# A change to a kernel

A Trainium2 kernel in raw Bass. Each change is traced through the code before it is run; then its result is given, and at the end why.

## The inputs

From the reference program:

~~~python
kernel_name = 'mk_prb_d1_jaxref_r8_69f707'
~~~

The reference program's inputs, by name, type and shape:

~~~text
L0_attn_x: float32 [16, 256, 128]
L0_attn_W: float32 [128, 128]
L0_attn_b: float32 [128]
L0_ffn_gate_w: float32 [8, 128]
L0_ffn_expert_bias: float32 [8]
L0_ffn_w_up: float32 [8, 176, 128]
L0_ffn_w_down: float32 [8, 128, 176]
L0_ffn_shared_w_up: float32 [176, 128]
L0_ffn_shared_w_down: float32 [128, 176]
~~~

## The kernel

This version passes the check below. Parts that the changes do not touch are left out, as marked.

~~~python
from contextlib import ExitStack
import concourse.bass as bass
from concourse import mybir
ALU = mybir.AluOpType
ACT = mybir.ActivationFunctionType
F32 = mybir.dt.float32
BF16 = mybir.dt.bfloat16
I32 = mybir.dt.int32
U32 = mybir.dt.uint32
P = 128
D = 128
S = 256
E = 8
HID = 176
TAIL = HID - P
NH = E * HID
KT = NH // P
Q = 2
TILES = 4
CH = TILES * P
LN_EPS = 1e-5
ATT_EPS = 1e-7
W_AT, REST_AT, B_AT, EB_AT, EARLY = 0, D, D + 64, D + 65, D + 65 + E
SUP_AT, SDOWN_AT, STAIL_AT, LATE = 0, P, P + D, P + D + D
def moe_attention_kernel(nc, x, early, late, up, down, out):
    NCH = x.shape[0]
    with ExitStack() as ctx:
        def sb(name, shape, dt=F32):
            return ctx.enter_context(nc.sbuf_tensor(name, shape, dt))
        def ps(name, shape, dt=F32):
            return ctx.enter_context(nc.psum_tensor(name, shape, dt))
        def sem(name):
            return ctx.enter_context(nc.semaphore(name))
# ... lines 34 to 48 left out
        inv_dist = sb("inv_dist", [P, 2 * P])
        decay = sb("decay", [P, 4 * P])
        minus_half = sb("minus_half", [P, TILES])
        eps = sb("eps", [P, 1])
        std = sb("std", [P, TILES])
        unused = sb("unused", [P, 2])
        x_sb = sb("x_sb", [P, NCH, TILES, D])
        stats = sb("stats", [P, 2, TILES, 6])
        meanvar = sb("meanvar", [P, 2, TILES, 2])
        var_eps = sb("var_eps", [P, TILES])
        neg_mean = sb("neg_mean", [P, 2, TILES])
        rstd = sb("rstd", [P, 2, TILES])
        xn = sb("xn", [P, NCH, TILES, D + 2])
        xnT = sb("xnT", [P, 4, CH])
        xnTb = sb("xnTb", [P, 4, CH], BF16)
        projT = sb("projT", [P, 2, CH])
        weighted = sb("weighted", [P, 2, Q, 2 * S])
        probs = sb("probs", [P, 2, Q, 2 * S])
        rowsum = sb("rowsum", [P, Q, 2])
        rownorm = sb("rownorm", [P, Q, 2])
        scaled = sb("scaled", [P, 2, 2, D])
        resid = sb("resid", [P, 2, TILES, D])
        final = sb("final", [P, NCH, TILES, D])
        gate_sign = sb("gate_sign", [P, 1])
        expneg = sb("expneg", [P, S])
        onep = sb("onep", [P, TILES, E])
        scores = sb("scores", [P, TILES, E])
        biased = sb("biased", [P, TILES, 2 * E])
        top8 = sb("top8", [P, TILES, E])
        pair = sb("pair", [P, TILES, E])
        marked = sb("marked", [P, TILES, 2 * E])
# ... lines 80 to 83 left out
        hiddenT = sb("hiddenT", [P, 2, TILES, KT, P], BF16)
        srelu = sb("srelu", [P, 2, CH])
        shidden = sb("shidden", [P, 2, CH])
        rest_relu = sb("rest_relu", [P, 2, S])
        rest_hidden = sb("rest_hidden", [P, 4, S])
        h_ps = ps("h_ps", [P, 3 * CH])
        dots_ps = ps("dots", [P, CH])
        small = ps("small", [P, CH])
        side = ps("side", [P, CH])
        out_ps = ps("out_ps", [P, 2 * CH])
        x_loaded = [sem(f"x_loaded{c}") for c in range(NCH)]
        x_first = [sem(f"x_first{h}") for h in range(2)]
        eps_set, std_made, first_rstd = sem("eps_set"), sem("std_made"), sem("first_rstd")
        decay_turned, decay_copied = sem("decay_turned"), sem("decay_copied")
        early_loaded, late_loaded = sem("early_loaded"), sem("late_loaded")
        up_cast, down_cast = sem("up_cast"), sem("down_cast")
        ident_step, ident_made = sem("ident_step"), sem("ident_made")
        iotas_made, ones_set, halves_set = sem("iotas_made"), sem("ones_set"), sem("halves_set")
        fillers_set, decay_step, inverse_made, decay_made = (
            sem("fillers_set"), sem("decay_step"), sem("inverse_made"), sem("decay_made"))
        stats_step, stats_ready, rstd_step, rstd_ready, xn_ready = (
            sem("stats_step"), sem("stats_ready"), sem("rstd_step"), sem("rstd_ready"), sem("xn_ready"))
        first_xn_ready, fourth_xn_ready = sem("first_xn_ready"), sem("fourth_xn_ready")
        first_half_made, first_half_taken = sem("first_half_made"), sem("first_half_taken")
        xT_made, xT_taken, xTb_ready = sem("xT_made"), sem("xT_taken"), sem("xTb_ready")
        top_found, pair_set, marks_set, hot_step = sem("top_found"), sem("pair_set"), sem("marks_set"), sem("hot_step")
        sign_step, sign_set = sem("sign_step"), sem("sign_set")
        rest_made, logits_taken, rest_taken, rest_squared = (
            sem("rest_made"), sem("logits_taken"), sem("rest_taken"), sem("rest_squared"))
        expT_made, expT_taken = sem("expT_made"), sem("expT_taken")
        proj_made, proj_taken = sem("proj_made"), sem("proj_taken")
        dots_made, dots_taken = sem("dots_made"), sem("dots_taken")
        tanh_done, exp_done, masked = sem("tanh_done"), sem("exp_done"), sem("masked")
        attn_made, attn_step, attn_taken = sem("attn_made"), sem("attn_step"), sem("attn_taken")
        attn_scaled, first_resid = sem("attn_scaled"), sem("first_resid")
        pool_squared = sem("pool_squared")
        second_scaled, second_resid = sem("second_scaled"), sem("second_resid")
        topk_step, gates_ready = sem("topk_step"), sem("gates_ready")
        h_made, h_taken, squared = sem("h_made"), sem("h_taken"), sem("squared")
        half_made, half_taken, half_squared = sem("half_made"), sem("half_taken"), sem("half_squared")
        ident_narrowed, turned, turned_taken = (
            sem("ident_narrowed"), sem("turned"), [sem(f"turned_taken{part}") for part in range(3)])
        hT_loaded = [[sem(f"hT_loaded{par}{t}") for t in range(TILES)] for par in range(2)]
        first_proj_made, first_proj_taken = sem("first_proj_made"), sem("first_proj_taken")
        second_xn_ready = sem("second_xn_ready")
        sup_made, sup_taken, sup_squared = sem("sup_made"), sem("sup_taken"), sem("sup_squared")
        out_made, sdown_made, final_ready, stored = sem("out_made"), sem("sdown_made"), sem("final_ready"), sem("stored")
        WARM = 10
        HALF = NH // 2
        PARTS = ((0, 4), (4, 8), (8, KT))
        K = 2
        MARK = 2.0 ** 127
        def wait(engine, s, value):
            if value > 0:
                engine.wait_ge(s, value)
        def exp_bank(c):
            return small[:, S:2 * S] if c else out_ps[:, CH:CH + S]
        def proj_bank(c):
            return small if c > 1 else side
        def attend_bank(c, q):
            return out_ps[:, CH:2 * CH] if c == 0 and q == 1 else side[:, :]
        LAST = NCH - 1
        def shared_bank(c):
            if c == 0:
                return out_ps[:, 0:CH]
            return (small if c == LAST else side)[:, :]
        def dots_bank(c, q):
            return out_ps[:, CH:2 * CH] if c == 0 and q == 1 else dots_ps[:, :]
        def out_bank(h):
            return out_ps[:, h * CH:h * CH + 2 * P]
        def out_at(c, t):
            if c == LAST and t == TILES - 1:
                return dots_ps[:, 0:P]
            return out_bank(t // 2)[:, (t % 2) * P:(t % 2 + 1) * P]
        def scores_at(c):
            if c > 0:
                return scores[:, :, :]
            return out_ps[:, 0:TILES * E].rearrange("p (t e) -> p t e", t=TILES)
        def turn_at(part):
            return h_ps[:, part * CH:(part + 1) * CH].bitcast(BF16)
        def squares(c, t):
            return TILES * c + t + 1 - (c > 0)
        def xns(c, t):
            return TILES * (c - 1) + t + 1 - 2 * (c > 1)
        def hT_count(c):
            return 16 * (c // 2 + 1)
        block = ctx.enter_context(nc.Block())
        @block.sync
        def _(sp):
            def load_x(c):
                sp.dma_start(x_sb[:, c, :, :].rearrange("p t d -> p (t d)"), x[c, :, :]).then_inc(x_loaded[c], 16)
            def turn(c, t):
                if c == 0 and t == TILES - 1:
                    sp.wait_ge(pool_squared, 1)
                else:
                    sp.wait_ge(squared, squares(c, t))
                wait(sp, out_made, TILES * (c - 2) + t + 1)
                sp.dma_start_transpose(hiddenT[:, c % 2, t, :, :], hidden[:, t, :]).then_inc(hT_loaded[c % 2][t], 16)
            def store_last(h):
                sp.wait_ge(final_ready, 2 * LAST + h + 1)
                sp.dma_start(out[LAST, :, 2 * h * D:(2 * h + 2) * D],
                             final[:, LAST, 2 * h:2 * h + 2, :].rearrange("p t d -> p (t d)")).then_inc(stored, 16)
            def store_tile(t):
                sp.wait_ge(final_ready, 2 * LAST + TILES - t + 1)
                sp.dma_start(out[LAST, :, t * D:(t + 1) * D], final[:, LAST, t, :]).then_inc(stored, 16)
            def store(c):
                sp.wait_ge(final_ready, 2 * (c + 1))
                sp.dma_start(out[c, :, :], final[:, c, :, :].rearrange("p t d -> p (t d)")).then_inc(stored, 16)
            sp.dma_start(x_sb[:, 0, 0:2, :].rearrange("p t d -> p (t d)"), x[0, :, 0:2 * D]).then_inc(x_first[0], 16)
            load_x(1)
            load_x(2)
            sp.dma_start(late_sb[:, :], late).then_inc(late_loaded, 16)
            for c in range(3, NCH):
                load_x(c)
            for k in range(1, NCH):
                turn(k - 1, 0)
                turn(k - 1, 1)
                turn(k - 1, 2)
                if k >= 2:
                    store(k - 2)
                turn(k - 1, 3)
            for t in range(TILES - 1):
                turn(LAST, t)
            store(LAST - 1)
            store_last(0)
            store_tile(3)
            store_tile(2)
            sp.wait_ge(stored, 16 * (NCH + 2))
        @block.gpsimd
        def _(pool):
            g = nc.gpsimd
            g.iota(dist_i[:, 0:2 * P], pattern=[[1, 2 * P]], base=0, channel_multiplier=-1).then_inc(iotas_made, 1)
            g.memset(ident[:, :], 0.0).then_inc(ident_step, 1)
            pool.wait_ge(ident_step, 1)
            g.affine_select(out=ident[:, :], in_=ident[:, :], compare_op=ALU.not_equal, fill=1.0, base=0,
                            pattern=[[-1, P]], channel_multiplier=1).then_inc(ident_made, 1)
            g.memset(minus_half[:, :], -0.5).then_inc(halves_set, 1)
            def rsqrt(c):
                wait(pool, rstd_ready, c - 1)
                pool.wait_ge(stats_ready, c + 1)
                g.tensor_scalar(var_eps[:, :], meanvar[:, c % 2, :, 1], LN_EPS, 1.0, ALU.add, ALU.mult
                                ).then_inc(rstd_step, 1)
                g.tensor_scalar(neg_mean[:, c % 2, :], meanvar[:, c % 2, :, 0], -1.0, 0.0, ALU.mult, ALU.add
                                ).then_inc(rstd_step, 1)
                pool.wait_ge(rstd_step, 2 * c)
                if c == 1:
                    pool.wait_ge(halves_set, 1)
                if c == 2:
                    pool.wait_ge(first_xn_ready, TILES - 1)
                elif c == 3:
                    pool.wait_ge(second_xn_ready, 2)
                g.tensor_tensor(rstd[:, c % 2, :], var_eps[:, :], minus_half[:, :], ALU.pow).then_inc(rstd_ready, 1)
            def normalize(c, at=0, to=TILES):
                pool.wait_ge(rstd_ready, c)
                for t in range(at, to):
                    g.tensor_scalar(xn[:, c, t, 0:D], x_sb[:, c, t, :], neg_mean[:, c % 2, t:t + 1],
                                    rstd[:, c % 2, t:t + 1], ALU.add, ALU.mult).then_inc(xn_ready, 1)
            def normalize_fourth():
                t = TILES - 1
                pool.wait_ge(first_rstd, 1)
                g.tensor_scalar(xn[:, 0, t, 0:D], x_sb[:, 0, t, :], meanvar[:, 0, t, 0:1],
                                rstd[:, 0, t:t + 1], ALU.subtract, ALU.mult).then_inc(fourth_xn_ready, 1)
            def make_gates(c):
                pool.wait_ge(marks_set, c + 1)
                g.tensor_scalar(hot[:, :, :], marked[:, :, 0:E], MARK, None, ALU.is_equal).then_inc(hot_step, 1)
                pool.wait_ge(hot_step, c)
                wait(pool, h_taken, TILES * (c - 1))
                g.tensor_tensor(gates[:, c % 2, :, :], hot[:, :, :], scores[:, :, :], ALU.mult).then_inc(gates_ready, 1)
            def finish_decay():
                pool.wait_ge(inverse_made, 1)
                for at in (3, 0):
                    g.affine_select(out=decay[:, at * P:(at + 1) * P], in_=decay[:, 0:P],
                                    compare_op=ALU.not_equal, fill=0.0, base=0, pattern=[[-1, P]],
                                    channel_multiplier=1).then_inc(decay_made, 1)
            def narrow(c):
                pool.wait_ge(xT_taken, c + 1)
                if c == 0:
                    pool.wait_ge(first_half_taken, 1)
                wait(pool, h_made, TILES * (c - 3))
                g.tensor_copy(xnTb[:, c % 4, :], xnT[:, c % 4, :]).then_inc(xTb_ready, 1)
            def mask(c, q):
                pool.wait_ge(exp_done, Q * c + q + 1)
                own = probs[:, c % 2, q, :].rearrange("p (n s) -> p n s", s=P)[:, 0:4:3, :]
                g.affine_select(out=own, in_=own, compare_op=ALU.not_equal, fill=0.0, base=0,
                                pattern=[[0, 2], [-1, P]], channel_multiplier=1).then_inc(masked, 1)
            def square_shared(c):
                pool.wait_ge(sup_taken, c + 1)
                wait(pool, sdown_made, c - 1)
                g.tensor_tensor(shidden[:, c % 2, :], srelu[:, c % 2, :], srelu[:, c % 2, :], ALU.mult
                                ).then_inc(sup_squared, 1)
            def add_x(c):
                pool.wait_ge(attn_scaled, c + 1)
                wait(pool, final_ready, 2 * (c - 1))
                g.tensor_tensor(resid[:, c % 2, 0:2, :], scaled[:, c % 2, :, :], x_sb[:, c, 0:2, :], ALU.add
                                ).then_inc(first_resid, 1)
            def add_second_x():
                pool.wait_ge(second_scaled, 1)
                g.tensor_tensor(resid[:, 0, 2:4, :], scaled[:, 1, :, :], x_sb[:, 0, 2:4, :], ALU.add
                                ).then_inc(second_resid, 1)
            def square_rest(c):
                pool.wait_ge(rest_taken, c + 1)
                wait(pool, sdown_made, c - 3)
                g.tensor_tensor(rest_hidden[:, c % 4, :], rest_relu[:, c % 2, :], rest_relu[:, c % 2, :], ALU.mult
                                ).then_inc(rest_squared, 1)
            def square_first_chunk_end():
                pool.wait_ge(h_taken, TILES)
                g.tensor_tensor(hidden[:, TILES - 1, :], gated[:, TILES - 1, :], gated[:, TILES - 1, :], ALU.mult
                                ).then_inc(pool_squared, 1)
            def narrow_ident():
                pool.wait_ge(ident_made, 1)
                g.tensor_copy(ident_b[:, :], ident[:, :]).then_inc(ident_narrowed, 1)
            g.memset(xn[:, :, :, D:D + 2], 1.0).then_inc(ones_set, 1)
            g.dma_start(upT[:, :], up).then_inc(up_cast, 16)
            finish_decay()
            g.dma_start(downT[:, :, :].rearrange("p k d -> p (k d)"), down).then_inc(down_cast, 16)
            normalize_fourth()
            narrow(0)
            rsqrt(1)
            normalize(1, 0, 2)
            rsqrt(2)
            normalize(2, 0, 3)
            narrow(1)
            normalize(2, 3, 4)
            mask(0, 0)
            mask(0, 1)
            square_rest(0)
            square_shared(0)
            mask(1, 0)
            make_gates(1)
            square_first_chunk_end()
            add_second_x()
            mask(1, 1)
            rsqrt(3)
            add_x(0)
            normalize(3)
            narrow(2)
            square_rest(1)
            mask(2, 0)
            make_gates(2)
            square_rest(2)
            narrow_ident()
            add_x(1)
            square_shared(1)
            mask(2, 1)
            narrow(3)
            for k in range(3, NCH + 1):
                f, c = k, k - 1
                add_x(c)
                if f < NCH:
                    square_rest(f)
                if k + 1 < NCH:
                    rsqrt(k + 1)
                if k + 1 < NCH:
                    normalize(k + 1)
                if f < NCH:
                    make_gates(f)
                square_shared(c)
                if f < NCH:
                    mask(f, 0)
                if f < NCH:
                    mask(f, 1)
                if k + 1 < NCH:
                    narrow(k + 1)
        @block.scalar
        def _(act):
            a = nc.scalar
            act.dma_start(x_sb[:, 0, 2:4, :].rearrange("p t d -> p (t d)"), x[0, :, 2 * D:4 * D]).then_inc(x_first[1], 16)
            act.dma_start(early_sb[:, :], early).then_inc(early_loaded, 16)
            def root():
                act.wait_ge(eps_set, 1)
                a.activation(unused[:, 0:1], eps[:, :], ACT.Sqrt)
                act.wait_ge(stats_ready, 1)
                a.activation(std[:, :], meanvar[:, 0, :, 1], ACT.Sqrt, bias=eps[:, :]).then_inc(std_made, 1)
                a.activation(unused[:, 1:2], eps[:, :], ACT.Exp)
            def take_xT(c):
                act.wait_ge(xT_made, c + 1)
                wait(act, sup_made, c - 3)
                wait(act, dots_made, Q * (c - 3))
                wait(act, xTb_ready, c - 3)
                if c == 0:
                    a.activation(xnT[:, 0, S:CH], dots_ps[:, 0:S], ACT.Copy).then_inc(xT_taken, 1)
                else:
                    a.activation(xnT[:, c % 4, :], small[:, :], ACT.Copy).then_inc(xT_taken, 1)
            def copy_decay():
                act.wait_ge(decay_turned, 1)
                a.activation(decay[:, 2 * P:3 * P], out_ps[:, 0:P], ACT.Copy).then_inc(decay_copied, 1)
            def exp_logits(c):
                act.wait_ge(rest_made, c + 1)
                if c == 0:
                    act.wait_ge(sign_set, 2)
                wait(act, expT_made, c)
                a.activation(expneg[:, :], small[:, 0:S], ACT.Exp, scale=gate_sign[:, :]).then_inc(logits_taken, 1)
            def relu_rest(c):
                act.wait_ge(rest_made, c + 1)
                wait(act, rest_squared, c - 1)
                a.activation(rest_relu[:, c % 2, :], small[:, 0:S], ACT.Relu).then_inc(rest_taken, 1)
            def take_pair(c):
                act.wait_ge(top_found, c + 1)
                if c == 0:
                    act.wait_ge(fillers_set, 2)
                wait(act, marks_set, c)
                a.activation(pair[:, :, 0:2], top8[:, :, 0:2], ACT.Copy).then_inc(pair_set, 1)
            def take_first_proj(half):
                act.wait_ge(early_loaded, 16)
                act.wait_ge(proj_made if half else first_proj_made, 1)
                cols = slice(half * S, (half + 1) * S)
                a.activation(projT[:, 0, cols], side[:, cols], ACT.Identity, bias=b_sb
                             ).then_inc(proj_taken if half else first_proj_taken, 1)
            def take_proj(c):
                act.wait_ge(proj_made, c + 1)
                wait(act, dots_made, Q * (c - 1))
                a.activation(projT[:, c % 2, :], proj_bank(c)[:, :], ACT.Identity, bias=b_sb).then_inc(proj_taken, 1)
            def take_tanh(c, q):
                act.wait_ge(dots_taken, Q * c + q + 1)
                a.activation(weighted[:, c % 2, q, :], weighted[:, c % 2, q, :], ACT.Tanh).then_inc(tanh_done, 1)
            def take_exp(c, q):
                act.wait_ge(tanh_done, Q * c + q + 1)
                wait(act, attn_made, Q * (c - 2) + q + 1)
                a.activation(probs[:, c % 2, q, :], weighted[:, c % 2, q, :], ACT.Exp).then_inc(exp_done, 1)
            def relu_shared(c):
                act.wait_ge(sup_made, c + 1)
                wait(act, sup_squared, c - 1)
                a.activation(srelu[:, c % 2, :], shared_bank(c), ACT.Relu).then_inc(sup_taken, 1)
            def scale_attention(c):
                act.wait_ge(attn_step, 2 * Q * c + 2)
                if c == 1:
                    act.wait_ge(second_resid, 1)
                wait(act, first_resid, c - 1)
                for t in range(2):
                    last = a.activation(scaled[:, c % 2, t, :], side[:, t * (D + 1):t * (D + 1) + D], ACT.Identity,
                                        scale=rownorm[:, 0, t:t + 1])
                last.then_inc(attn_scaled, 1)
            def scale_second():
                act.wait_ge(attn_step, 4)
                for t in range(2):
                    last = a.activation(scaled[:, 1, t, :], attend_bank(0, 1)[:, t * (D + 1):t * (D + 1) + D],
                                        ACT.Identity, scale=rownorm[:, 1, t:t + 1])
                last.then_inc(second_scaled, 1)
            def square_last():
                t = TILES - 1
                act.wait_ge(hT_loaded[(LAST - 1) % 2][t], hT_count(LAST - 1))
                act.wait_ge(half_taken, TILES)
                a.activation(hidden[:, t, 0:HALF], gated[:, t, 0:HALF], ACT.Square).then_inc(half_squared, 1)
                act.wait_ge(h_taken, TILES * NCH)
                a.activation(hidden[:, t, HALF:NH], gated[:, t, HALF:NH], ACT.Square).then_inc(squared, 1)
            def take_turned(part):
                at, to = PARTS[part]
                act.wait_ge(turned, part + 1)
                act.wait_ge(out_made, TILES * (LAST - 1))
                a.activation(hiddenT[:, LAST % 2, TILES - 1, at:to, :].rearrange("p j n -> p (j n)"),
                             turn_at(part)[:, 0:(to - at) * P], ACT.Copy).then_inc(turned_taken[part], 1)
            def square(c, t):
                act.wait_ge(h_taken, TILES * c + t + 1)
                if c >= 1:
                    act.wait_ge(hT_loaded[(c - 1) % 2][t], hT_count(c - 1))
                a.activation(hidden[:, t, :], gated[:, t, :], ACT.Square).then_inc(squared, 1)
            root()
            take_xT(0)
            copy_decay()
            take_first_proj(0)
# ... lines 444 to 446 left out
            take_pair(0)
            take_xT(1)
            take_tanh(0, 0)
            take_exp(0, 0)
# ... lines 451 to 458 left out
            relu_shared(0)
            take_xT(2)
            take_pair(1)
            take_exp(1, 0)
            scale_attention(0)
            square(0, 2)
            scale_second()
            relu_rest(2)
            exp_logits(2)
            take_tanh(1, 1)
            take_exp(1, 1)
            scale_attention(1)
            square(1, 0)
            take_proj(2)
            square(1, 1)
            take_pair(2)
            take_tanh(2, 0)
            take_exp(2, 0)
            square(1, 2)
            relu_shared(1)
            take_xT(3)
            take_tanh(2, 1)
            square(1, 3)
            take_exp(2, 1)
            for k in range(3, NCH):
                f, c = k, k - 1
                exp_logits(f)
                relu_rest(f)
                scale_attention(c)
                square(c, 0)
                square(c, 1)
                take_proj(f)
                take_pair(f)
                relu_shared(c)
                square(c, 2)
                take_tanh(f, 0)
                if f + 1 < NCH:
                    take_xT(f + 1)
                take_exp(f, 0)
                square(c, 3)
                take_tanh(f, 1)
                take_exp(f, 1)
            square(LAST, 0)
            scale_attention(LAST)
            square(LAST, 1)
            relu_shared(LAST)
            square(LAST, 2)
            square_last()
            take_turned(0)
            take_turned(2)
        @block.vector
        def _(dve):
            v = nc.vector
            def set_constants():
                v.memset(eps[:, :], LN_EPS).then_inc(eps_set, 1)
                v.memset(gate_sign[:, :], 0.0).then_inc(sign_step, 1)
                v.memset(biased[:, :, E:2 * E], -MARK).then_inc(fillers_set, 1)
                v.memset(pair[:, :, 2:E], -MARK).then_inc(fillers_set, 1)
                dve.wait_ge(sign_step, 1)
                for at in (0, 64):
                    v.memset(gate_sign[at:at + E, :], -1.0).then_inc(sign_set, 1)
            def decay_distance():
                dve.wait_ge(iotas_made, 1)
                v.scalar_tensor_tensor(out=dist[:, :], in0=dist_i[:, :], scalar=-1.0, in1=dist_i[:, :],
                                       op0=ALU.mult, op1=ALU.max).then_inc(decay_step, 1)
                dve.wait_ge(decay_step, 1)
                v.tensor_scalar(inv_dist[:, :], dist[:, :], ATT_EPS, None, ALU.add).then_inc(decay_step, 1)
                dve.wait_ge(decay_step, 2)
            def decay_inverse(at, to):
                v.reciprocal(decay[:, at:to], inv_dist[:, at:to]).then_inc(inverse_made, 1)
            def norm_stats(c):
                order = (2, 3, 0, 1) if c == 0 else range(TILES)
                if c > 0:
                    dve.wait_ge(x_loaded[c], 16)
                for t in order:
                    if c == 0 and t % 2 == 0:
                        dve.wait_ge(x_first[t // 2], 16)
                    v.bn_stats(stats[:, c % 2, t, :], x_sb[:, c, t, :]).then_inc(stats_step, 1)
                dve.wait_ge(stats_step, TILES * (c + 1))
                if c == 2:
                    dve.wait_ge(first_xn_ready, TILES - 1)
                    dve.wait_ge(fourth_xn_ready, 1)
                elif c == 3:
                    dve.wait_ge(second_xn_ready, 2)
                for t in range(TILES):
                    last = v.bn_aggr(meanvar[:, c % 2, t, :], stats[:, c % 2, t, :])
                last.then_inc(stats_ready, 1)
            def normalize_first():
                dve.wait_ge(std_made, 1)
                v.reciprocal(rstd[:, 0, :], std[:, :]).then_inc(first_rstd, 1)
                dve.wait_ge(first_rstd, 1)
                for t in range(TILES - 1):
                    v.tensor_scalar(xn[:, 0, t, 0:D], x_sb[:, 0, t, :], meanvar[:, 0, t, 0:1],
                                    rstd[:, 0, t:t + 1], ALU.subtract, ALU.mult).then_inc(first_xn_ready, 1)
            def normalize_second(t):
                dve.wait_ge(rstd_ready, 1)
                v.tensor_scalar(xn[:, 1, t, 0:D], x_sb[:, 1, t, :], meanvar[:, 1, t, 0:1],
                                rstd[:, 1, t:t + 1], ALU.subtract, ALU.mult).then_inc(second_xn_ready, 1)
            def take_first_half():
                dve.wait_ge(first_half_made, 1)
                v.tensor_copy(xnT[:, 0, 0:S], small[:, 0:S]).then_inc(first_half_taken, 1)
            def then(c, k):
                dve.wait_ge(topk_step, K * c + k)
            def route_one(c):
                dve.wait_ge(expT_made, c + 1)
                v.tensor_scalar(onep[:, :, :].rearrange("p (h i) e -> p i h e", h=2),
                                exp_bank(c).rearrange("p (i h n) -> p i h n", i=2, h=2)[:, :, :, 0:E],
                                1.0, None, ALU.add).then_inc(expT_taken, 1)
            def route_scores(c):
                dve.wait_ge(expT_taken, c + 1)
                wait(dve, gates_ready, c)
                if c == 0:
                    dve.wait_ge(decay_copied, 1)
                v.reciprocal(scores_at(c), onep[:, :, :]).then_inc(topk_step, 1)
            def route_bias(c):
                if c == 0:
                    dve.wait_ge(early_loaded, 16)
                then(c, 1)
                bias = ebias.rearrange("p (a e) -> p a e", a=1).to_broadcast([P, TILES, E])
                if c == 0:
                    dve.wait_ge(fillers_set, 2)
                v.tensor_tensor(biased[:, :, 0:E], scores_at(c), bias, ALU.add).then_inc(topk_step, 1)
            def route_top(c):
                then(c, 2)
                wait(dve, pair_set, c)
                for t in range(TILES):
                    last = v.max(top8[:, t, :], biased[:, t, 0:E])
                last.then_inc(top_found, 1)
            def route_mark(c):
                dve.wait_ge(pair_set, c + 1)
                wait(dve, hot_step, c - 1)
                for t in range(TILES):
                    last = v.match_replace(marked[:, t, 0:E + 6], pair[:, t, :], biased[:, t, 0:E + 6], MARK)
                last.then_inc(marks_set, 1)
            def route_gates_first():
                dve.wait_ge(marks_set, 1)
                v.scalar_tensor_tensor(out=gates[:, 0, :, :], in0=marked[:, :, 0:E], scalar=MARK, in1=scores_at(0),
                                       op0=ALU.is_equal, op1=ALU.mult).then_inc(gates_ready, 1)
            def weigh(c, q):
                if c == 0 and q == 0:
                    dve.wait_ge(decay_made, 2)
                    dve.wait_ge(decay_copied, 1)
                dve.wait_ge(dots_made, Q * c + q + 1)
                wait(dve, exp_done, Q * (c - 2) + q + 1)
                v.tensor_tensor(weighted[:, c % 2, q, :], dots_bank(c, q), decay[:, :], ALU.mult
                                ).then_inc(dots_taken, 1)
            def gate(c, t):
                dve.wait_ge(h_made, TILES * c + t + 1)
                if t == 0:
                    dve.wait_ge(gates_ready, c + 1)
                if c == 1 and t == TILES - 1:
                    dve.wait_ge(pool_squared, 1)
                elif c >= 1:
                    dve.wait_ge(squared, squares(c - 1, t))
                share = gates[:, c % 2, t, :].rearrange("p (e a) -> p e a", a=1).to_broadcast([P, E, HID])
                v.scalar_tensor_tensor(out=gated[:, t, :].rearrange("p (e h) -> p e h", e=E),
                                       in0=h_ps[:, 0:NH].rearrange("p (e h) -> p e h", e=E), scalar=0.0, in1=share,
                                       op0=ALU.max, op1=ALU.mult).then_inc(h_taken, 1)
            def gate_halves(t):
                dve.wait_ge(squared, squares(LAST - 1, t))
                for half in range(2):
# ... lines 620 to 627 left out
                    v.scalar_tensor_tensor(out=gated[:, t, cols].rearrange("p (e h) -> p e h", e=E // 2),
                                           in0=h_ps[:, cols].rearrange("p (e h) -> p e h", e=E // 2), scalar=0.0,
                                           in1=share, op0=ALU.max, op1=ALU.mult
                                           ).then_inc(h_taken if half else half_taken, 1)
            def attend_sums(c, q):
                dve.wait_ge(attn_made, Q * c + q + 1)
                if q == 0:
                    wait(dve, attn_scaled, c)
                sums = attend_bank(c, q)[:, 0:2 * (D + 1)].rearrange("p (t n) -> p t n", t=2)[:, :, D]
                v.tensor_scalar(rowsum[:, q, :], sums, ATT_EPS, None, ALU.add).then_inc(attn_step, 1)
            def attend_norm(c, q):
                dve.wait_ge(attn_step, 2 * (Q * c + q) + 1)
                v.reciprocal(rownorm[:, q, :], rowsum[:, q, :]).then_inc(attn_step, 1)
            def attend(c):
                dve.wait_ge(attn_step, 2 * (Q * c + 1) + 2)
                for t in range(2):
                    last = v.scalar_tensor_tensor(
                        out=resid[:, c % 2, 2 + t, :], in0=attend_bank(c, 1)[:, t * (D + 1):t * (D + 1) + D],
                        scalar=rownorm[:, 1, t:t + 1], in1=x_sb[:, c, 2 + t, :],
                        op0=ALU.mult, op1=ALU.add)
                last.then_inc(attn_taken, 1)
# ... lines 649 to 663 left out
            def finish_tile(t):
                dve.wait_ge(out_made, TILES * LAST + (TILES if t == 2 else TILES - 1))
                dve.wait_ge(attn_taken, LAST)
                v.tensor_tensor(final[:, LAST, t, :], out_at(LAST, t), resid[:, LAST % 2, t, :], ALU.add
                                ).then_inc(final_ready, 1)
# ... lines 669 to 758 left out
            attend_norm(LAST, 1)
            finish(LAST, 0)
            attend(LAST)
            finish_tile(3)
            finish_tile(2)
        @block.tensor
        def _(pe):
            t_ = nc.tensor
            def transpose_x(c):
                if c == 0:
                    pe.wait_ge(ident_made, 1)
                if c == 1:
                    pe.wait_ge(rest_taken, 1)
                elif c == 2:
                    pe.wait_ge(expT_taken, 2)
                elif c > 2:
                    pe.wait_ge(proj_taken, c)
                for t in range(TILES):
                    if c == 0 and t < TILES - 1:
                        pe.wait_ge(first_xn_ready, t + 1)
                    elif c == 0:
                        pe.wait_ge(fourth_xn_ready, 1)
                    else:
                        pe.wait_ge(second_xn_ready, t - 1) if c == 1 and t > 1 else pe.wait_ge(xn_ready, xns(c, t))
                    bank, at = (dots_ps, t * P - S) if c == 0 and t >= 2 else (small, t * P)
                    last = t_.transpose(bank[:, at:at + P], xn[:, c, t, 0:D], ident[:, :])
                    if c == 0 and t == 1:
                        last.then_inc(first_half_made, 1)
                last.then_inc(xT_made, 1)
            def turn_decay():
                pe.wait_ge(inverse_made, 3)
                t_.transpose(out_ps[:, 0:P], decay[:, P:2 * P], ident[:, :]).then_inc(decay_turned, 1)
            def rest(c):
                if c == 0:
                    pe.wait_ge(early_loaded, 16)
                    pe.wait_ge(first_half_taken, 1)
                for h in range(2):
                    if c > 0 or h == 1:
                        pe.wait_ge(xT_taken, c + 1)
                    last = t_.matmul(small[64 * h:64 * h + 64, 0:S], restT, xnT[:, c % 4, h * S:(h + 1) * S],
                                     start=True, stop=True)
                last.then_inc(rest_made, 1)
            def transpose_exp(c):
                pe.wait_ge(logits_taken, c + 1)
                if c > 0:
                    pe.wait_ge(rest_taken, c + 1)
                for i in range(2):
                    last = t_.transpose(exp_bank(c)[:, i * P:(i + 1) * P], expneg[:, i * P:(i + 1) * P], ident[:, :])
                last.then_inc(expT_made, 1)
            def project_first(half):
                pe.wait_ge(early_loaded, 16)
                if half:
                    pe.wait_ge(xT_taken, 1)
                else:
                    pe.wait_ge(first_half_taken, 1)
                cols = slice(half * S, (half + 1) * S)
                t_.matmul(side[:, cols], W_sb, xnT[:, 0, cols], start=True, stop=True
                          ).then_inc(proj_made if half else first_proj_made, 1)
            def project(c):
                if c == 1:
                    pe.wait_ge(proj_taken, 1)
                    pe.wait_ge(xT_taken, 2)
                elif c > 1:
                    pe.wait_ge(expT_taken, c + 1)
                t_.matmul(proj_bank(c)[:, :], W_sb, xnT[:, c % 4, :], start=True, stop=True).then_inc(proj_made, 1)
            def dots(c, q):
                if c == 0 and q == 0:
                    pe.wait_ge(first_proj_taken, 1)
                else:
                    pe.wait_ge(proj_taken, c + 1)
                if c == 0 and q == 1:
                    pe.wait_ge(expT_taken, 1)
                if c == 1 and q == 0:
                    pe.wait_ge(dots_taken, 1)
                elif c > 0:
                    pe.wait_ge(dots_taken, Q * c + q)
                for k in range(2):
                    at = q * S + k * P
                    last = t_.matmul(dots_bank(c, q)[:, k * S:(k + 1) * S], xnT[:, c % 4, at:at + P],
                                     projT[:, c % 2, q * S:(q + 1) * S], start=True, stop=True)
                last.then_inc(dots_made, 1)
            def attend(c, q):
                pe.wait_ge(masked, Q * c + q + 1)
                if c == 0 and q == 0:
                    pe.wait_ge(ones_set, 1)
                if q == 0:
                    if c == 0:
                        pe.wait_ge(proj_taken, 2)
                    elif c == 1:
                        pe.wait_ge(attn_scaled, 1)
                    else:
                        pe.wait_ge(sup_taken, c)
                elif c == 0:
                    pe.wait_ge(dots_taken, 2)
                else:
                    pe.wait_ge(attn_scaled, c + 1)
                for t in range(2):
# ... lines 856 to 860 left out
            def shared_main(c):
                if c == 0:
                    pe.wait_ge(late_loaded, 16)
                    pe.wait_ge(gates_ready, 1)
                if c == LAST:
                    pe.wait_ge(proj_taken, c + 1)
                elif c > 0:
                    pe.wait_ge(attn_taken, c)
                t_.matmul(shared_bank(c), supT, xnT[:, c % 4, :], start=True, stop=True).then_inc(sup_made, 1)
            def up_tile(c, t):
                if c == 0 and t == 0:
                    pe.wait_ge(up_cast, 16)
                if t == 0:
                    pe.wait_ge(xTb_ready, c + 1)
                wait(pe, h_taken, TILES * c + t)
                for at in range(0, NH, CH):
                    to = min(at + CH, NH)
                    last = t_.matmul(h_ps[:, at:to], xnTb[:, c % 4, t * P:(t + 1) * P], upT[:, at:to],
                                     start=True, stop=True)
                last.then_inc(h_made, 1)
            def up_by_bank(t):
                if t == 0:
                    pe.wait_ge(xTb_ready, NCH)
                for bank, at in enumerate(range(0, NH, CH)):
                    to = min(at + CH, NH)
# ... lines 886 to 908 left out
            def shared_down_main(c):
                pe.wait_ge(sup_squared, c + 1)
                for t in range(TILES):
                    last = t_.matmul(out_at(c, t), shidden[:, c % 2, t * P:(t + 1) * P], sdown_main,
                                     start=False, stop=(t < 2 and c < LAST), skip_group_check=True)
                last.then_inc(sdown_made, 1)
            def down_tile(c, t):
                if c == 0 and t == 0:
                    pe.wait_ge(down_cast, 16)
                    pe.wait_ge(sup_taken, 1)
                if t == 0:
                    wait(pe, final_ready, 2 * c - 1)
                pe.wait_ge(hT_loaded[c % 2][t], hT_count(c))
                for j in range(KT):
                    last = t_.matmul(out_at(c, t), hiddenT[:, c % 2, t, j, :], downT[:, j, :],
                                     start=(t == 0 and j == 0 and c < LAST),
                                     stop=((t >= 2 or c == LAST) and j == KT - 1), skip_group_check=True)
                last.then_inc(out_made, 1)
            def turn_last():
                pe.wait_ge(ident_narrowed, 1)
                for part, (at, to) in enumerate(PARTS):
                    if part == 0:
                        pe.wait_ge(half_squared, 1)
                        pe.wait_ge(half_taken, TILES)
                    if part == 1:
                        pe.wait_ge(squared, squares(LAST, TILES - 1))
                    for j in range(at, to):
                        last = t_.transpose(turn_at(part)[:, (j - at) * P:(j - at + 1) * P],
                                            hidden[:, TILES - 1, j * P:(j + 1) * P], ident_b[:, :])
                    last.then_inc(turned, 1)
            def down_last():
                t = TILES - 1
                for part, (at, to) in enumerate(PARTS):
                    pe.wait_ge(turned_taken[part], 1)
                    for j in range(at, to):
                        last = t_.matmul(out_at(LAST, t), hiddenT[:, LAST % 2, t, j, :], downT[:, j, :],
                                         start=False, stop=(j == KT - 1), skip_group_check=True)
                last.then_inc(out_made, 1)
            def warm_up():
                pe.wait_ge(ident_made, 1)
                for _ in range(WARM):
                    t_.matmul(out_ps[:, 0:P], ident[:, :], ident[:, :], start=True, stop=True)
# ... lines 951 to 974 left out
            rest(2)
            up_tile(1, 0)
            attend(1, 0)
            down_tile(0, 1)
            shared_down_rest(0)
            transpose_exp(2)
            up_tile(1, 1)
            shared_down_main(0)
            project(2)
            attend(1, 1)
            up_tile(1, 2)
            dots(2, 0)
            down_tile(0, 2)
            down_tile(0, 3)
            up_tile(1, 3)
            transpose_x(3)
            dots(2, 1)
            shared_main(1)
            down_tile(1, 0)
            down_tile(1, 1)
            for k in range(3, NCH):
                f, c, o = k, k - 1, k - 2
                up_tile(c, 0)
                attend(c, 0)
                shared_down_rest(o)
                rest(f)
                up_tile(c, 1)
                shared_down_main(o)
                down_tile(o, 2)
                transpose_exp(f)
                attend(c, 1)
                project(f)
                up_tile(c, 2)
                shared_main(c)
                dots(f, 0)
                down_tile(o, 3)
                up_tile(c, 3)
                if f + 1 < NCH:
                    transpose_x(f + 1)
                dots(f, 1)
                down_tile(c, 0)
                down_tile(c, 1)
            c, o = LAST, LAST - 1
            up_by_bank(0)
            attend(c, 0)
            shared_main(c)
            up_by_bank(1)
            shared_down_rest(o)
            shared_down_main(o)
            up_by_bank(2)
            attend(c, 1)
            down_tile(o, 2)
            down_tile(o, 3)
            up_by_bank(3)
# ... lines 1029 to 1035 left out
def kernel(**inputs):
    import numpy as _np
    import concourse.bacc as _bacc
    from concourse import mybir as _mybir
    from concourse.bass_utils import run_bass_kernel_spmd as _run
    get = {n: _np.asarray(a) for n, a in inputs.items()}
    f32 = _np.float32
    x = get["L0_attn_x"]
    NB = x.shape[0]
    NCH = NB // Q
# ... lines 1046 to 1063 left out
    for name, a in (("x", x_in), ("early", early), ("late", late), ("up", up), ("down", down)):
        a = _np.ascontiguousarray(a)
        arrays[f"in_{name}"] = a
        args.append(nc.dram_tensor(f"in_{name}", a.shape, _mybir.dt.from_np(a.dtype), kind="ExternalInput").ap())
    args.append(nc.dram_tensor("out_y", (NCH, P, TILES * D), _mybir.dt.float32, kind="ExternalOutput").ap())
# ... lines 1069 to 1073 left out
~~~

## The check

Each version is built for the chip and then run in the instruction-level simulator with its race detector on. The run must end, and the outputs must be finite and agree with the reference within bounds. A version can fail by a data race, a semaphore race, a deadlock, NaN or inf, wrong values, a read of memory that it has not written, or a refusal by the build. The simulator fills memory that was never written with NaN and refuses most reads of bytes that still belong to an earlier tile.

## Change 1, to the kernel above

~~~diff
--- before.py
+++ after.py
@@ -5,6 +5,7 @@
 ACT = mybir.ActivationFunctionType
 F32 = mybir.dt.float32
 BF16 = mybir.dt.bfloat16
+U16 = mybir.dt.uint16
 I32 = mybir.dt.int32
 U32 = mybir.dt.uint32
 P = 128
@@ -61,6 +62,8 @@
         xn = sb("xn", [P, NCH, TILES, D + 2])
         xnT = sb("xnT", [P, 4, CH])
         xnTb = sb("xnTb", [P, 4, CH], BF16)
+        planes = sb("planes", [P, 2, 2, TILES, D], U16)
+        planesT = sb("planesT", [P, 2, 2, CH], U16)
         projT = sb("projT", [P, 2, CH])
         weighted = sb("weighted", [P, 2, Q, 2 * S])
         probs = sb("probs", [P, 2, Q, 2 * S])
@@ -106,6 +109,8 @@
         first_xn_ready, fourth_xn_ready = sem("first_xn_ready"), sem("fourth_xn_ready")
         first_half_made, first_half_taken = sem("first_half_made"), sem("first_half_taken")
         xT_made, xT_taken, xTb_ready = sem("xT_made"), sem("xT_taken"), sem("xTb_ready")
+        planes_split, planes_turned, xT_merged = (
+            sem("planes_split"), [sem(f"planes_turned{par}") for par in range(2)], sem("xT_merged"))
         top_found, pair_set, marks_set, hot_step = sem("top_found"), sem("pair_set"), sem("marks_set"), sem("hot_step")
         sign_step, sign_set = sem("sign_step"), sem("sign_set")
         rest_made, logits_taken, rest_taken, rest_squared = (
@@ -132,6 +137,7 @@
         HALF = NH // 2
         PARTS = ((0, 4), (4, 8), (8, KT))
         K = 2
+        BY_DMA = 3
         MARK = 2.0 ** 127
         def wait(engine, s, value):
             if value > 0:
@@ -167,6 +173,10 @@
             return TILES * (c - 1) + t + 1 - 2 * (c > 1)
         def hT_count(c):
             return 16 * (c // 2 + 1)
+        def merges(c):
+            return c - BY_DMA + 1
+        def planes_count(c):
+            return 16 * ((c - BY_DMA) // 2 + 1)
         block = ctx.enter_context(nc.Block())
         @block.sync
         def _(sp):
@@ -179,6 +189,13 @@
                     sp.wait_ge(squared, squares(c, t))
                 wait(sp, out_made, TILES * (c - 2) + t + 1)
                 sp.dma_start_transpose(hiddenT[:, c % 2, t, :, :], hidden[:, t, :]).then_inc(hT_loaded[c % 2][t], 16)
+            def turn_planes(c):
+                sp.wait_ge(planes_split, merges(c))
+                wait(sp, xT_merged, merges(c - 2))
+                sp.dma_start_transpose(
+                    planesT[:, c % 2, :, :].bitcast(BF16).rearrange("p h (t n) -> p (h t) n", n=P),
+                    planes[:, c % 2, :, :, :].bitcast(BF16).rearrange("p h t d -> p (h t d)")
+                ).then_inc(planes_turned[c % 2], 16)
             def store_last(h):
                 sp.wait_ge(final_ready, 2 * LAST + h + 1)
                 sp.dma_start(out[LAST, :, 2 * h * D:(2 * h + 2) * D],
@@ -198,6 +215,10 @@
             for k in range(1, NCH):
                 turn(k - 1, 0)
                 turn(k - 1, 1)
+                if k == 2:
+                    turn_planes(3)
+                elif 2 < k < NCH - 1:
+                    turn_planes(k + 1)
                 turn(k - 1, 2)
                 if k >= 2:
                     store(k - 2)
@@ -255,8 +276,24 @@
                     g.affine_select(out=decay[:, at * P:(at + 1) * P], in_=decay[:, 0:P],
                                     compare_op=ALU.not_equal, fill=0.0, base=0, pattern=[[-1, P]],
                                     channel_multiplier=1).then_inc(decay_made, 1)
+            def split(c):
+                pool.wait_ge(xn_ready, xns(c, TILES - 1))
+                wait(pool, planes_turned[c % 2], planes_count(c) - 16)
+                g.tensor_copy(planes[:, c % 2, :, :, :],
+                              xn[:, c, :, 0:D].bitcast(U16).rearrange("p t (d h) -> p h t d", h=2)
+                              ).then_inc(planes_split, 1)
+            def merge(c):
+                pool.wait_ge(planes_turned[c % 2], planes_count(c))
+                wait(pool, sup_made, c - 3)
+                wait(pool, dots_made, Q * (c - 3))
+                wait(pool, xTb_ready, c - 3)
+                g.tensor_copy(xnT[:, c % 4, :].bitcast(U16).rearrange("p (n h) -> p h n", h=2),
+                              planesT[:, c % 2, :, :]).then_inc(xT_merged, 1)
             def narrow(c):
-                pool.wait_ge(xT_taken, c + 1)
+                if c < BY_DMA:
+                    pool.wait_ge(xT_taken, c + 1)
+                else:
+                    pool.wait_ge(xT_merged, merges(c))
                 if c == 0:
                     pool.wait_ge(first_half_taken, 1)
                 wait(pool, h_made, TILES * (c - 3))
@@ -317,6 +354,7 @@
             add_x(0)
             normalize(3)
             narrow(2)
+            split(3)
             square_rest(1)
             mask(2, 0)
             make_gates(2)
@@ -324,22 +362,26 @@
             narrow_ident()
             add_x(1)
             square_shared(1)
+            merge(3)
             mask(2, 1)
             narrow(3)
             for k in range(3, NCH + 1):
                 f, c = k, k - 1
                 add_x(c)
+                if k + 1 < NCH:
+                    rsqrt(k + 1)
+                    normalize(k + 1)
                 if f < NCH:
                     square_rest(f)
                 if k + 1 < NCH:
-                    rsqrt(k + 1)
-                if k + 1 < NCH:
-                    normalize(k + 1)
+                    split(k + 1)
                 if f < NCH:
                     make_gates(f)
                 square_shared(c)
                 if f < NCH:
                     mask(f, 0)
+                if k + 1 < NCH:
+                    merge(k + 1)
                 if f < NCH:
                     mask(f, 1)
                 if k + 1 < NCH:
@@ -476,7 +518,6 @@
             take_exp(2, 0)
             square(1, 2)
             relu_shared(1)
-            take_xT(3)
             take_tanh(2, 1)
             square(1, 3)
             take_exp(2, 1)
@@ -492,8 +533,6 @@
                 relu_shared(c)
                 square(c, 2)
                 take_tanh(f, 0)
-                if f + 1 < NCH:
-                    take_xT(f + 1)
                 take_exp(f, 0)
                 square(c, 3)
                 take_tanh(f, 1)
@@ -771,8 +810,6 @@
                     pe.wait_ge(rest_taken, 1)
                 elif c == 2:
                     pe.wait_ge(expT_taken, 2)
-                elif c > 2:
-                    pe.wait_ge(proj_taken, c)
                 for t in range(TILES):
                     if c == 0 and t < TILES - 1:
                         pe.wait_ge(first_xn_ready, t + 1)
@@ -792,8 +829,11 @@
                 if c == 0:
                     pe.wait_ge(early_loaded, 16)
                     pe.wait_ge(first_half_taken, 1)
+                if c >= BY_DMA:
+                    pe.wait_ge(proj_taken, c)
+                    pe.wait_ge(xT_merged, merges(c))
                 for h in range(2):
-                    if c > 0 or h == 1:
+                    if 0 < c < BY_DMA or c == 0 and h == 1:
                         pe.wait_ge(xT_taken, c + 1)
                     last = t_.matmul(small[64 * h:64 * h + 64, 0:S], restT, xnT[:, c % 4, h * S:(h + 1) * S],
                                      start=True, stop=True)
@@ -987,7 +1027,6 @@
             down_tile(0, 2)
             down_tile(0, 3)
             up_tile(1, 3)
-            transpose_x(3)
             dots(2, 1)
             shared_main(1)
             down_tile(1, 0)
@@ -1009,8 +1048,6 @@
                 dots(f, 0)
                 down_tile(o, 3)
                 up_tile(c, 3)
-                if f + 1 < NCH:
-                    transpose_x(f + 1)
                 dots(f, 1)
                 down_tile(c, 0)
                 down_tile(c, 1)
~~~

### Trace

1. The hunks in order.
- `U16`: new dtype.
- `planes` [P,2,2,TILES,D], `planesT` [P,2,2,CH], uint16 SBUF, slot `c % 2`.
- Semaphores `planes_split`, `planes_turned[0..1]`, `xT_merged`.
- `BY_DMA = 3`; `merges(c) = c-2`; `planes_count(c) = 16*((c-3)//2+1)`.
- SP `turn_planes(c)`: DMA transpose `planes` to `planesT`, after `turn(k-1,1)`, for c = 3..LAST.
- Pool `split` (`xn` to `planes`), `merge` (`planesT` to `xnT[c%4]`), `narrow` waits `xT_merged` for c≥3.
- Pool order: `split(3)`, `merge(3)`; in the loop `rsqrt`/`normalize` move ahead of `square_rest(f)`, `split(k+1)` and `merge(k+1)` are added.
- ACT: `take_xT(c≥3)` removed.
- PE: `transpose_x(c≥3)` removed; `rest(c≥3)` waits `proj_taken >= c` and `xT_merged` instead of `xT_taken`.

2. Layout and legality. `xn[:, c, :, 0:D]` as uint16 is [P,4,256]; `(d h) -> h t d` puts half h of element d in plane h. The transpose turns eight 128×128 two-byte blocks (h,t): `planesT[d, h, t*128+n]` = half h of `xn[n, t, d]`. `merge` writes it at uint16 index `2n+h` of `xnT`, the address of half h of fp32 column n. That equals what `transpose_x` and `take_xT` produced. The Trainium skill, "DMA: Bandwidth & Descriptors", asks of a DMA transpose HWDGE, an SBUF destination, a 2-byte dtype and 32-byte alignment; slots are 2048 bytes apart, all four hold if the allocator aligns the base. It also warns that transposes from two streams corrupt each other: `turn` and `turn_planes` are both issued from SP, one stream. Both Pool copies are SBUF to SBUF, uint16 to uint16, three free dims; values below 65536 survive an fp32 path exactly. Space grows by 8 KiB per partition; the total cannot be formed (lines 34-48 and 80-83 are left out).

3. NaN patterns. A low half viewed as BF16 can carry an all-ones exponent, roughly one element in 256. The DMA moves bytes and the merge restores the fp32 bits, so no NaN reaches an output. Whether the simulator tests DMA data for finiteness, the Trainium skill does not say; this stays an open risk.

4. `planes`. Writer `split(c)` waits `xn_ready >= xns(c,3)`: c=3 gives 8+4-2 = 10; Pool increments are 2 (chunk 1) + 4 + 4 = 10. c=4 gives 14. Reader `turn_planes(c)` waits `planes_split >= c-2`: 1 for c=3, 2 for c=4. Overwrite: `planes_count(c)-16` is 0 for c=3,4, 16 for c=5 on parity 1 (turn 3), 16 for c=6 on parity 0 (turn 4), 32 for c=7. Each names the previous reader of that slot.

5. `planesT` and its semaphore. `merge(c)` waits `planes_turned[c%2] >= planes_count(c)`: 16, 16, 32, 32 for c=3..6. `turn_planes(c)` waits `xT_merged >= c-4`: none for c=3,4; 1 (merge 3) for c=5. Can two DMAs share one semaphore in flight? Turn 5 issues only after merge 3, which waited for turn 3's full 16. The SP loop yields c=3 at k=2 and c=k+1 up to k=NCH-2, so c=LAST is the last; Pool's `split`/`merge` cover the same range.

6. `xnT[c%4]` overwrite by `merge(c)`. Readers of chunk c-4: `shared_main` (`sup_made >= c-3`), `dots` (`dots_made >= 2(c-3)`), `narrow` (`xTb_ready >= c-3`), and `rest`, `project`. For c=4: `sup_made >= 1`, `dots_made >= 2`, `xTb_ready >= 1`. `dots(c-4,1)` waits `proj_taken`, so follows `project`. `rest(c-4)`: Pool's earlier `square_rest(c-1)` waited `rest_taken >= c`, which follows `rest_made >= c`. New readers: `rest(c)` waits `xT_merged >= c-2` outright; `project(f)`, `shared_main`, `dots` stand behind it in PE's queue; `narrow(c)` waits itself.

7. Waits removed with `transpose_x(c)`: `proj_taken >= c`, `xn_ready`. With `take_xT(c)`: `xT_made`, `sup_made`, `dots_made`, `xTb_ready`, and the `xT_taken` increment. Who guards `small` now? `rest(f)` writes `small[:, 0:S]`. Last readers: `take_proj(f-1)` (closed by the new `proj_taken >= c`; for f=3 that is takes 0,1,2), `route_one(f-1)` (`project(f-1)` waited `expT_taken >= f`), `relu_rest`/`exp_logits(f-1)` (`transpose_exp(f-1)` waited both). `shared_main(LAST)` writes `small` only after `proj_taken >= LAST+1`. PE's `attend(c)` reads are left out (856-860); if they read `xn` of chunk c, `masked` follows `dots`, `merge`, `split` and `xn_ready`.

8. Remaining waits on `xT_taken`: `narrow` c<3, `rest` c<3, `project(1)`, `project_first`; the highest is 3, reached by `take_xT(2)`. ACT's waits on `sup_made`, `dots_made`, `xTb_ready` in `take_xT(c)` guarded only `xnT`. Did later ACT work lean on them? `take_exp`, `square`, `take_tanh(2,1)` each carry their own waits for the buffers they touch.

9. Deadlock, chunk 3. `split(3)` needs only `normalize(3)`. `turn_planes(3)` stands after `turn(1,1)`, needing `square(1,1)`: `h_taken >= 6`, `up_tile(1,1)`, `make_gates(1)`, `scale_attention(1)`; their Pool sources `narrow(1)`, `mask(1,0)`, `add_second_x`, and `square_rest(0)` precede `merge(3)`. On PE, `shared_down_rest(0)` and `down_tile(0,1)` precede as well, with early Pool sources. `merge(3)` thus runs; `rest(3)` then needs `take_proj(2)`, issued early on ACT.

10. Deadlock, trip k=3 (f=3, c=2). `merge(4)` needs `turn_planes(4)`, behind `turn(2,1)`: `square(2,1)` and `out_made >= 2`. `square(2,1)` needs `up_tile(2,1)`, behind `rest(3)` (merge 3), `attend(2,0)` (`mask(2,0)`, `relu_shared(1)`), `shared_down_rest(1)`, and `hT_loaded[1][1]`. `mask(3,0)` ahead of `merge(4)` needs `dots(3,0)`, behind `attend(2,1)` (`mask(2,1)`), `shared_down_main(1)`, `down_tile(1,2)` (`turn(1,2)`, behind `turn_planes(3)`); none needs `merge(4)`. Does SP block anything Pool needs? `turn(2,2)` sits behind `turn_planes(4)`, which needs `split(4)`, behind `square_rest(3)` (`relu_rest(3)`) and `rsqrt(4)` (`stats_ready >= 5`). `down_tile(2,2)` comes a trip later. `mask(3,1)` behind `merge(4)` feeds `attend(3,1)`, also next trip. Later trips shift by one with `xT_merged >= c-4` already met.

11. Moved `rsqrt(k+1)`. It now precedes `square_rest(f)` and waits `stats_ready >= k+2` from DVE's `norm_stats(k+1)`; DVE's order (669-758) is left out. A cycle needs `norm_stats(k+1)` behind something fed by `rest_squared >= k+1`; its consumers are `relu_rest(k+2)` and the down step of chunk k, on PE issued two trips later, while `normalize(k+1)` fed `transpose_x(k+1)` within trip k. Such a cycle would have stopped the earlier version too, since `square_rest` gates nothing DVE does before that point. Races: `rsqrt(c)` overwrites `neg_mean[c%2]`, `rstd[c%2]`, read by `normalize(c-2)`. For c=5: `split(4)` earlier waited `xn_ready >= 14`, covering `normalize(3)`; for c=4, `split(3)` waited 10, covering `normalize(2)`. `var_eps` is closed by `rstd_ready >= c-1`. DVE's `bn_aggr(c)` overwrites `meanvar[c%2]`, read by `rsqrt(c-2)`; the chain now runs through `merge(c-2)` and PE instead of `transpose_x(c-2)`, and depends on DVE's left-out order. If `norm_stats(c)` followed only work behind `transpose_x(c-2)`, that work is behind `rest(c-2)` or earlier; this cannot be settled from the printed lines.

12. Weighing. No printed line gives a certain fault. The riskiest new access is `rest(f)` writing `small` without `take_xT` in front, closed by `pe.wait_ge(proj_taken, c)`; `merge` overwriting `xnT` is closed by its three waits. Open possibilities, in order: NaN-looking BF16 halves in the DMA transpose (step 3), the `meanvar` order (step 11), SBUF space or a builder limit (step 2). The forecast is a pass.

Verdict before the run: it passes the check (chance of passing: 57 in 100).

### Result

The version produced NaN or inf.

~~~text
NonfiniteError: planes has 267 nan elements, 0.203704833984375%
~~~

## Trying a fix

Step 3 left this open: 267 of 131,072 elements, one slot of `planes`, low halves read as NaN through `.bitcast(BF16)` in `turn_planes`. The repair must name bytes as integers; dropping both casts leaves uint16 views with the same size and layout. `hidden`, the other transposed source, likely holds BF16 numbers.

~~~diff
--- before.py
+++ after.py
@@ -194,6 +194,6 @@
                 wait(sp, xT_merged, merges(c - 2))
                 sp.dma_start_transpose(
-                    planesT[:, c % 2, :, :].bitcast(BF16).rearrange("p h (t n) -> p (h t) n", n=P),
-                    planes[:, c % 2, :, :, :].bitcast(BF16).rearrange("p h t d -> p (h t d)")
+                    planesT[:, c % 2, :, :].rearrange("p h (t n) -> p (h t) n", n=P),
+                    planes[:, c % 2, :, :, :].rearrange("p h t d -> p (h t d)")
                 ).then_inc(planes_turned[c % 2], 16)
             def store_last(h):
~~~

An integer element has no NaN pattern, so a finiteness test of `planes` has nothing to find, and the transpose still moves two-byte elements to the same addresses. Counts, waits and space are unchanged. The main new risk is a builder that accepts only bf16 or fp16 for the transpose. A second fault could also lie behind this one: the `meanvar` order of step 11 rests on left-out lines. A pass is likelier than not. Chance of passing: 77 in 100.

The patched version passed the check.

The run confirms that the BF16 view was what the check refused; the patched version was not run on a chip. The patch only quiets the check: the program moves the same bytes to the same addresses, and no overlap or part of the change is given up. "must name bytes as integers" is too strong: keeping low halves out of the DMA would also do. What `hidden` holds rests on left-out lines.

## Why change 1 failed

The rule, drawn from the message and the passing patch, is that the simulator tests the source of a DMA for NaN under the dtype it is viewed as, even in a pure move; the run shows it for the source of a DMA transpose. Before the change, `transpose_x` and `take_xT` read these values as whole fp32.

Likely only the checker objects: the Trainium skill, "DMA: Bandwidth & Descriptors", allows no cast on HWDGE. It lists bf16 and fp16 for the ucode-transpose path, so the pass settles nothing about uint16 on the chip.

The trace in hindsight. Step 3 reached the cause and left it as "an open risk". It argued "so no NaN reaches an output", although the check lists "NaN or inf" among the failures without limiting it to outputs. Its own rate, one in 256, over the 65536 low halves of one slot gives about 256 all-ones exponents. Of these about 254 are NaN patterns and the rest infinities, on any schedule.

Step 12 put these halves first among the open possibilities, yet said "No printed line gives a certain fault" and forecast a pass. A NaN view that was nearly certain should have set the forecast.

The counts of steps 4 and 5 hold on recount. Step 2's "three free dims" is true of `split` only: the copy in `merge` has two, and the result does not turn on it. Step 11's "would have stopped the earlier version too" was not shown from printed lines. The patched version keeps the moved `rsqrt`, the `meanvar` order and the added space, and the check reported no fault there.

To carry over. When a change moves raw bits, such as the low halves of fp32 values, under a float view, count the NaN patterns of that view (for BF16, 254 in 65536). This simulator rejected such a view even though the data was only moved.
